# A change to a kernel

A Trainium2 kernel in Tile for eight cores. Each change is traced through the code before it is run; then its result is given, and at the end why.

## The inputs

From the reference program:

~~~python
kernel_name = 'mk_prb_d1_jaxref_r8_8176f8'
~~~

The reference program's inputs, by name, type and shape, before any split over the cores:

~~~text
L0_attn_h: bfloat16 [4, 512, 128]
L0_attn_Wq: bfloat16 [128, 1024]
L0_attn_Wk: bfloat16 [128, 1024]
L0_attn_Wv: bfloat16 [128, 1024]
L0_attn_Wo: bfloat16 [1024, 128]
L0_attn_gamma: bfloat16 [128]
L0_attn_beta: bfloat16 [128]
L0_ffn_router_w: bfloat16 [8, 128]
L0_ffn_gate_w: bfloat16 [8, 128, 256]
L0_ffn_gate_b: bfloat16 [8, 256]
L0_ffn_up_w: bfloat16 [8, 128, 256]
L0_ffn_up_b: bfloat16 [8, 256]
L0_ffn_down_w: bfloat16 [8, 256, 128]
L0_ffn_down_b: bfloat16 [8, 128]
~~~

## The kernel

This version passes the check below.

~~~python
import math
from concourse import bass, mybir
from concourse.libnrt import (
    PhysicalAddress,
    get_dma_mask_from_physical,
    logical_to_physical_core_id,
)
FP32 = mybir.dt.float32
BF16 = mybir.dt.bfloat16
U32 = mybir.dt.uint32
ACT = mybir.ActivationFunctionType
OP = mybir.AluOpType
AX = mybir.AxisListType
CORES = 8
P = 128
D = 128
NH = 8
DH = 64
TOK = 512
NE = 8
LN_EPS = 1e-5
WARM = 8
SUM_MAX = 2.0**60
SUM_MIN = 2.0**-60
L = D - 1
EVAC = (3, 5, 6, 7)
MANUAL = {mybir.EngineType.PE, mybir.EngineType.DVE, mybir.EngineType.Activation}
SCALE = 1.0 / math.sqrt(DH)
def input_shard_spec():
    return {
        "L0_attn_h": (("core_a", "core_b"), None, None),
    }
def _peer(arm, rank):
    logical = arm.logical - arm.logical % CORES + rank
    phys = logical_to_physical_core_id(logical, arm.node_id_4, trn_type="TRN2")
    return PhysicalAddress.from_phys(phys), get_dma_mask_from_physical(arm.pa.phys, phys)
def kernel(tc, ins, outs):
    from contextlib import ExitStack
    nc = tc.nc
    h = ins["L0_attn_h"]
    out = outs[0]
    groups = [list(range(CORES))]
    with ExitStack() as ctx:
        cp = ctx.enter_context(tc.sbuf_pool(name="const", bufs=1))
        fp = ctx.enter_context(tc.sbuf_pool(name="fall", bufs=2))
        wp = ctx.enter_context(tc.sbuf_pool(name="work", bufs=NE))
        dp = ctx.enter_context(tc.tile_pool(name="dram", bufs=1, space=bass.MemoryType.DRAM))
        sm = ctx.enter_context(tc.psum_pool(name="sm", bufs=2))
        scores_pool = ExitStack()
        big = scores_pool.enter_context(tc.psum_pool(name="big", bufs=3))
        x = cp.tile([P, 4, D], BF16, name="x")
        nc.sync.dma_start(
            out=x[:].rearrange("p (f n) d -> p f (n d)", n=2),
            in_=h[0, :, :].rearrange("(f p n) d -> p f (n d)", f=2, n=2),
        )
        wk = cp.tile([P, 512], BF16, name="wk")
        wq = cp.tile([P, 512], BF16, name="wq")
        wv = cp.tile([P, 512], BF16, name="wv")
        wo = cp.tile([P, 4, D], BF16, name="wo")
        hs = nc.sync.partition_id() % 2
        nc.sync.dma_start(out=wk[:], in_=ins["L0_attn_Wk"][:, bass.ds(hs * 512, 512)])
        nc.sync.dma_start(out=wq[:], in_=ins["L0_attn_Wq"][:, bass.ds(hs * 512, 512)])
        nc.sync.dma_start(out=wv[:], in_=ins["L0_attn_Wv"][:, bass.ds(hs * 512, 512)])
        rw = cp.tile([NE, D], BF16, name="rw")
        nc.sync.dma_start(out=rw[:], in_=ins["L0_ffn_router_w"][:, :])
        gw = cp.tile([P, NE, 256], BF16, name="gw")
        uw = cp.tile([P, NE, 256], BF16, name="uw")
        dw = cp.tile([P, NE, 2, D], BF16, name="dw")
        db = cp.tile([P, D], BF16, name="db")
        gam = cp.tile([P, D], BF16, name="gam")
        nc.sync.dma_start(out=wo[:], in_=ins["L0_attn_Wo"][bass.ds(hs * 512, 512), :].rearrange("(c p) d -> p c d", p=P))
        last = cp.tile([P, 2, NE, 256], BF16, name="last")
        for k, (w, n) in enumerate(((gw, "gate"), (uw, "up"))):
            nc.sync.dma_start(out=w[0:L, :, :], in_=ins[f"L0_ffn_{n}_w"][:, 0:L, :].rearrange("e d f -> d e f"))
            nc.sync.dma_start(out=w[L:D, :, :], in_=ins[f"L0_ffn_{n}_b"][:, :].unsqueeze(0))
        for k, n in enumerate(("gate", "up")):
            row = ins[f"L0_ffn_{n}_w"][:, L : L + 1, :].rearrange("e o f -> o e f")
            nc.sync.dma_start(out=last[0:L, k, :, :], in_=row.to_broadcast([L, NE, 256]))
        nc.sync.dma_start(out=dw[:], in_=ins["L0_ffn_down_w"].rearrange("e (p c) d -> p e c d", c=2))
        nc.sync.dma_start(out=gam[:], in_=ins["L0_attn_gamma"][:].partition_broadcast(P))
        nc.scalar.preload_act_table_set("natural_log_exp_and_others")
        with tc.manual_schedule(engines={mybir.EngineType.DVE}):
            ident = cp.tile([P, P], BF16, name="ident")
            nc.vector.memset(ident[:], 0.0)
            ones = cp.tile([P, TOK], BF16, name="ones")
            nc.vector.memset(ones[:], 1.0)
            eps = cp.tile([P, 1], FP32, name="eps")
            nc.vector.memset(eps[:], LN_EPS)
            mhalf = cp.tile([P, 2], FP32, name="mhalf")
            nc.vector.memset(mhalf[:], -0.5)
            hv = nc.vector.partition_id() % 2
        identf = cp.tile([P, P], FP32, name="identf")
        nc.gpsimd.affine_select(
            out=ident[:], in_=ident[:], compare_op=OP.not_equal, fill=1.0, base=0,
            pattern=[[-1, P]], channel_multiplier=1,
        )
        nc.gpsimd.memset(db[:], 0.0)
        nc.sync.dma_start(out=db[32:33, :], in_=ins["L0_attn_beta"][:].unsqueeze(0))
        xb = cp.tile([P, 256], BF16, name="xb")
        nc.sync.dma_start(out=xb[L:D, :], in_=ones[0:1, 0:256])
        nc.sync.dma_start(out=db[0:NE, :], in_=ins["L0_ffn_down_b"][:, :])
        hp = nc.gpsimd.partition_id() % 2
        vaug = cp.tile([P, 4, NH, DH + 1], BF16, name="vaug")
        iota = cp.tile([P, 2, NE], FP32, name="iota")
        recv = cp.tile([P, CORES, 2 * D], BF16, name="recv")
        prcv = cp.tile([P, 2 * D + 2], BF16, name="prcv")
        warm = big.tile([P, 2, TOK], FP32, name="big")
        for _ in range(WARM):
            nc.tensor.matmul(warm[:, 0, :], lhsT=ones[:, 0:P], rhs=ones[:], start=True, stop=True)
        xf = x[:].rearrange("p t d -> p (t d)")
        def tile_of(t):
            first = hv * 256 if t < 2 else 256 - hv * 256
            return xf[:, bass.ds(first + (t % 2) * D, D)]
        st = cp.tile([P, 4, 6], FP32, name="st")
        mv = cp.tile([P, 4, 3], FP32, name="mv")
        xn = cp.tile([P, 4, D], BF16, name="xn")
        xnT = cp.tile([P, TOK], BF16, name="xnT")
        rwT = cp.tile([P, NE], BF16, name="rwT")
        xT = cp.tile([P, 256], BF16, name="xT")
        xo = cp.tile([P, 2, D], BF16, name="xo")
        raw = cp.tile([P, 3, NE], FP32, name="raw")
        hident = cp.tile([P, P], BF16, name="hident")
        qT = cp.tile([P, 4, TOK], BF16, name="qT")
        kT = cp.tile([P, 4, TOK], BF16, name="kT")
        nc.gpsimd.tensor_copy(xo[:], x[:, bass.ds(hp * 2, 2), :])
        with tc.manual_schedule(engines=MANUAL):
            for hf in range(2):
                ts = slice(2 * hf, 2 * hf + 2)
                for t in (2 * hf, 2 * hf + 1):
                    nc.vector.bn_stats(st[:, t, :], tile_of(t))
                for t in (2 * hf, 2 * hf + 1):
                    nc.vector.bn_aggr(mv[:, t, 0:2], st[:, t, :])
                nc.scalar.activation(mv[:, ts, 2], mv[:, ts, 1], ACT.Ln, bias=eps[:, 0:1])
                nc.scalar.activation(mv[:, ts, 2], mv[:, ts, 2], ACT.Exp, scale=-0.5)
            for t in range(4):
                nc.vector.tensor_scalar(
                    xn[:, t, :], tile_of(t), mv[:, t, 0:1], mv[:, t, 2:3], OP.subtract, OP.mult
                )
            for hf in range(2):
                pt = sm.tile([P, 256], BF16, name="sm")
                for k, t in enumerate((2 * hf, 2 * hf + 1)):
                    nc.tensor.transpose(pt[:, k * P : (k + 1) * P], xn[:, t, :], ident[:])
                if hf == 0:
                    nc.scalar.copy(xnT[:, hf * 256 : (hf + 1) * 256], pt[:])
                else:
                    nc.vector.tensor_copy(xnT[:, hf * 256 : (hf + 1) * 256], pt[:])
            for i, (w, dst, hf) in enumerate(((wk, kT, 0), (wq, qT, 0), (wq, qT, 1), (wk, kT, 1))):
                cols = slice(hf * 256, hf * 256 + 256)
                quarter = big.tile([P, 2, TOK], FP32, name="big")[:, 0, 0:256] if i in (0, 1, 2) else sm.tile([P, 256], FP32, name="sm")[:]
                nc.tensor.matmul(quarter, lhsT=w[:, 0:P], rhs=xnT[:, cols], start=True, stop=True)
                if i == 0:
                    nc.scalar.copy(dst[:, 0, cols], quarter)
                else:
                    nc.vector.tensor_copy(dst[:, 0, cols], quarter)
                if i == 1:
                    prt = warm[:, 1, :].bitcast(BF16)[:, 0 : 256 + NE]
                    nc.tensor.transpose(prt[:, 256 : 256 + NE], rw[:], ident[0:NE, 0:NE])
                    for t in range(2):
                        nc.tensor.transpose(prt[:, t * P : (t + 1) * P], xo[:, t, :], ident[:])
                    nc.vector.tensor_copy(rwT[:], prt[:, 256 : 256 + NE])
                    nc.vector.tensor_copy(xT[:], prt[:, 0:256])
        mvo = mv[:, 0:2, :]
        xnTo = xnT[:, 0:256]
        nc.gpsimd.tensor_copy(identf[:], ident[:])
        nc.gpsimd.memset(vaug[:, :, :, DH : DH + 1], 1.0)
        for e in range(NE):
            nc.gpsimd.memset(iota[:, :, e], float(e))
        nc.gpsimd.tensor_scalar(hident[:], ident[:], 0.5, None, OP.mult)
        nc.gpsimd.memset(recv[:].bitcast(FP32), 0.0)
        lg = cp.tile([P, 2, NE], FP32, name="lg")
        top = cp.tile([P, 2, 8], FP32, name="top")
        idx = cp.tile([P, 2, 8], U32, name="idx")
        idxf = cp.tile([P, 2, 2], FP32, name="idxf")
        ex = cp.tile([P, 2, NE], FP32, name="ex")
        zs = cp.tile([P, 2], FP32, name="zs")
        m0 = cp.tile([P, 2, NE], FP32, name="m0")
        m1 = cp.tile([P, 2, NE], FP32, name="m1")
        pe = cp.tile([P, 2, NE], FP32, name="pe")
        ss = cp.tile([P, 2], FP32, name="ss")
        peT = cp.tile([P, 256], BF16, name="peT")
        nc.gpsimd.memset(peT[:], 0.0)
        nc.gpsimd.memset(peT[32:33, :], 1.0)
        pdr = dp.tile([NE, 256], BF16, name="pdr")
        pbc = cp.tile([P, NE, 256], BF16, name="pbc")
        xnp = cp.tile([P, NE, 256], BF16, name="xnp")
        def bc(ap):
            return ap.unsqueeze(2).to_broadcast([P, 2, NE])
        def router_logits():
            pl = warm[:, 0, 0 : 3 * NE].rearrange("p (n e) -> p n e", n=3)
            nc.tensor.matmul(pl[:, 2, :], lhsT=ones[:, 0:P], rhs=rwT[:], start=True, stop=True)
            for t in range(2):
                nc.tensor.matmul(
                    pl[:, t, :], lhsT=xT[:, t * P : (t + 1) * P], rhs=rwT[:], start=True, stop=True
                )
            nc.vector.tensor_copy(raw[:], pl)
        def router_top():
            nc.gpsimd.tensor_tensor(m0[:], raw[:, 2:3, :].to_broadcast([P, 2, NE]), bc(mvo[:, :, 0]), OP.mult)
            nc.gpsimd.tensor_tensor(lg[:], raw[:, 0:2, :], m0[:], OP.subtract)
            for t in range(2):
                nc.vector.max(top[:, t, :], lg[:, t, :])
            for t in range(2):
                nc.vector.max_index(idx[:, t, :], top[:, t, :], lg[:, t, :])
        def router_mask():
            nc.vector.tensor_copy(idxf[:], idx[:, :, 0:2])
            nc.vector.tensor_tensor(m0[:], iota[:], idxf[:, :, 0:1].to_broadcast([P, 2, NE]), OP.is_equal)
            nc.vector.tensor_tensor(m1[:], iota[:], idxf[:, :, 1:2].to_broadcast([P, 2, NE]), OP.is_equal)
            nc.gpsimd.tensor_tensor(lg[:], lg[:], bc(top[:, :, 0]), OP.subtract)
            nc.gpsimd.tensor_tensor(lg[:], lg[:], bc(mvo[:, :, 2]), OP.mult)
            nc.gpsimd.tensor_tensor(m0[:], m0[:], m1[:], OP.add)
        def router_exp():
            nc.scalar.activation(ex[:], lg[:], ACT.Exp)
        def router_probs():
            nc.gpsimd.tensor_tensor(pe[:], ex[:], m0[:], OP.mult)
            nc.vector.reduce_sum(zs[:], ex[:], axis=AX.X)
            nc.vector.reduce_sum(ss[:], pe[:], axis=AX.X)
        def router_scale():
            nc.vector.scalar_tensor_tensor(ss[:], zs[:], 1e-9, ss[:], OP.mult, OP.add)
            nc.vector.reciprocal(ss[:], ss[:])
            nc.gpsimd.tensor_tensor(pe[:], pe[:], bc(ss[:]), OP.mult)
        def router_spread():
            ppt = sm.tile([NE, 256], FP32, name="sm")
            for t in range(2):
                nc.tensor.transpose(ppt[:, t * P : (t + 1) * P], pe[:, t, :], identf[:])
            nc.vector.tensor_copy(peT[0:NE, :], ppt[:])
            nc.sync.dma_start(out=pdr[:], in_=peT[0:NE, :])
            for q in range(2):
                es = slice(q * 4, q * 4 + 4)
                nc.sync.dma_start(
                    out=pbc[:, es, :].rearrange("p e t -> p (e t)"),
                    in_=pdr[es, :].rearrange("e t -> (e t)").partition_broadcast(P),
                )
            nc.gpsimd.tensor_copy(xb[0:L, :], xnT[0:L, 0:256])
            for e in range(NE):
                nc.gpsimd.tensor_tensor(uw[0:L, e, :], uw[0:L, e, :], last[0:L, 1, e, :], OP.subtract)
            for e in range(NE):
                nc.gpsimd.tensor_tensor(xnp[:, e, :], xb[:], pbc[:, e, :], OP.mult)
        at = cp.tile([P, 4, NH * DH], BF16, name="at")
        atT = cp.tile([P, 4, TOK], BF16, name="atT")
        rinv = cp.tile([P, NH, 4], FP32, name="rinv")
        pts = [cp.tile([P, 4, 2, TOK], BF16, name=f"pt{c}") for c in range(4)]
        def scores_half(hf):
            ps = big.tile([P, 2, 2, 256], FP32, name="big")
            cols = slice(hf * 256, hf * 256 + 256)
            for jc in range(2):
                for k in range(2):
                    r = slice(k * DH, (k + 1) * DH)
                    nc.tensor.matmul(
                        ps[:, k, jc, :], lhsT=kT[r, 0, jc * P : (jc + 1) * P], rhs=qT[r, 0, cols],
                        start=True, stop=True,
                    )
            nc.scalar.activation(
                pts[0][:, 0:2, :, cols].rearrange("p j k i -> p k j i"), ps[:], ACT.Exp, scale=SCALE
            )
        def project(w, dst, c):
            pq = sm.tile([P, TOK], FP32, name="sm")
            nc.tensor.matmul(pq[:], lhsT=w[:, c * P : (c + 1) * P], rhs=xnT[:], start=True, stop=True)
            nc.vector.tensor_copy(dst[:, c, :], pq[:])
        def vproj(t):
            pv = sm.tile([P, TOK], FP32, name="sm")
            nc.tensor.matmul(pv[:], lhsT=xnT[:, t * P : (t + 1) * P], rhs=wv[:], start=True, stop=True)
            nc.vector.tensor_copy(vaug[:, t, :, 0:DH], pv[:].rearrange("p (n d) -> p n d", n=NH))
        def scores(c, jc):
            ps = big.tile([P, 2, TOK], FP32, name="big")
            for k in range(2):
                r = slice(k * DH, (k + 1) * DH)
                nc.tensor.matmul(
                    ps[:, k, :], lhsT=kT[r, c, jc * P : (jc + 1) * P], rhs=qT[r, c, :],
                    start=True, stop=True,
                )
            nc.scalar.activation(pts[c][:, jc, :, :], ps[:], ACT.Exp, scale=SCALE)
        pos = {}
        def pvmul(n, jcs=range(4)):
            c, k = divmod(n, 2)
            if 0 in jcs:
                pos[n] = sm.tile([P, 4, DH + 1], FP32, name="sm")
            po = pos[n]
            for jc in jcs:
                for it in range(4):
                    nc.tensor.matmul(
                        po[:, it, :], lhsT=pts[c][:, jc, k, it * P : (it + 1) * P], rhs=vaug[:, jc, n, :],
                        start=jc == 0 and it == 0, stop=jc == 3 and it == 3,
                    )
            if 3 in jcs:
                nc.vector.reciprocal(rinv[:, n, :], po[:, :, DH])
                nc.vector.tensor_mul(
                    at[:, :, n * DH : (n + 1) * DH], po[:, :, 0:DH],
                    rinv[:, n, :].unsqueeze(2).to_broadcast([P, 4, DH]),
                )
        def turn(c, pa=None):
            if pa is None:
                pa = sm.tile([P, TOK], BF16, name="sm")[:] if c == 0 else bank.tile([P, TOK], BF16, name="bank")[:]
            for it in range(4):
                nc.tensor.transpose(pa[:, it * P : (it + 1) * P], at[:, it, c * P : (c + 1) * P], ident[:])
            nc.vector.tensor_copy(atT[:, c, :], pa)
        hT = cp.tile([P, NE, 2, 256], BF16, name="hT")
        sgs, pus = {}, {}
        def gate_weights(q):
            es = slice(2 * q, 2 * q + 2)
            nc.vector.tensor_tensor(gw[0:L, es, :], gw[0:L, es, :], last[0:L, 0, es, :], OP.subtract)
        def gate(e):
            pg = bank.tile([P, 2, 256], FP32, name="bank")
            for c in range(2):
                nc.tensor.matmul(pg[:, c, :], lhsT=gw[:, e, c::2], rhs=xb[:], start=True, stop=True)
            sg = wp.tile([P, 2, 256], BF16, name="sg")
            nc.scalar.activation(sg[:], pg[:], ACT.Silu)
            sgs[e] = sg
        def first_gates():
            pg = big.tile([P, 2, TOK], FP32, name="big")
            for e in range(2):
                for c in range(2):
                    nc.tensor.matmul(
                        pg[:, e, c * 256 : (c + 1) * 256], lhsT=gw[:, e, c::2], rhs=xb[:], start=True, stop=True
                    )
            sg = wp.tile([P, 2, 2, 256], BF16, name="sg2")
            nc.scalar.activation(sg[:].rearrange("p e c t -> p e (c t)"), pg[:], ACT.Silu)
            for e in range(2):
                sgs[e] = sg[:, e, :, :]
        def up(e):
            pu = bank.tile([P, 2, 256], FP32, name="bank")
            for c in range(2):
                nc.tensor.matmul(pu[:, c, :], lhsT=uw[:, e, c::2], rhs=xnp[:, e, :], start=True, stop=True)
            pus[e] = pu
        def evac(e):
            su = wp.tile([P, 2, 256], BF16, name="su")
            nc.scalar.copy(su[:], pus[e][:])
            pus[e] = su
        def hidden(e, toks=slice(0, 256)):
            nc.vector.tensor_mul(hT[:, e, :, toks], pus[e][:, :, toks], sgs[e][:, :, toks])
        def down(e, ts=range(2)):
            for t in ts:
                for c in range(2):
                    nc.tensor.matmul(
                        pd[t], lhsT=hT[:, e, c, t * P : (t + 1) * P], rhs=dw[:, e, c, :],
                        start=False, stop=(e == NE - 1 and c == 1),
                    )
        good = cp.tile([P, 2], BF16, name="good")
        ext = cp.tile([P, 2], FP32, name="ext")
        flag = cp.tile([1, 1], U32, name="flag")
        def check_sums():
            sums = rinv[:].rearrange("p n t -> p (n t)")
            nc.vector.tensor_reduce(ext[:, 0:1], sums, axis=AX.X, op=OP.max)
            nc.vector.tensor_reduce(ext[:, 1:2], sums, axis=AX.X, op=OP.min)
            nc.vector.tensor_scalar(ext[:, 0:1], ext[:, 0:1], 1.0 / SUM_MIN, None, OP.is_le)
            nc.vector.scalar_tensor_tensor(
                good[:], ext[:, 1:2].to_broadcast([P, 2]), 1.0 / SUM_MAX, ext[:, 0:1].to_broadcast([P, 2]),
                OP.is_ge, OP.mult,
            )
        def count_sums():
            pc = bank.tile([P, 2], FP32, name="bank")
            nc.tensor.matmul(pc[:], lhsT=ones[:, 0:P], rhs=good[:], start=True, stop=True)
            nc.vector.tensor_copy(psend[:, 2 * D : 2 * D + 2], pc[:])
        psend = cp.tile([P, 2 * D + 2], BF16, name="psend")
        y = cp.tile([P, 2, D], FP32, name="y")
        with tc.manual_schedule(engines=MANUAL | {mybir.EngineType.Pool}):
            scores_half(0)
            router_logits()
            project(wk, kT, 1)
            scores_half(1)
            project(wq, qT, 1)
            scores(0, 2)
            vproj(0)
            router_top()
            scores(0, 3)
            vproj(1)
            router_mask()
            scores(1, 0)
            router_exp()
            project(wk, kT, 2)
            scores(1, 1)
            project(wq, qT, 2)
            scores(1, 2)
            vproj(2)
            vproj(3)
            router_probs()
            scores(1, 3)
            scores(2, 0)
            router_scale()
            pvmul(0)
            project(wk, kT, 3)
            scores(2, 1)
            router_spread()
            scores(2, 2)
            project(wq, qT, 3)
            pvmul(1)
            gate_weights(0)
            scores(2, 3)
            scores(3, 0)
            pvmul(2)
            gate_weights(1)
            pvmul(3)
            gate_weights(2)
            scores(3, 1)
            scores(3, 2)
            turn(0)
            gate_weights(3)
            scores(3, 3)
            nc.scalar.preload_act_table_set("silu_and_others")
            pvmul(4)
            first_gates()
            pvmul(5)
            scores_pool.close()
            bank = ctx.enter_context(tc.psum_pool(name="bank", bufs=6, reuse_waits="tile"))
            for _ in range(0):
                nc.tensor.matmul(bank.tile([P, 2], FP32, name="bank")[0:1, :], lhsT=ones[:, 0:1], rhs=good[:], start=True, stop=True)
            turn(1)
            pvmul(6, range(3))
            pvmul(7, range(3))
            pvmul(6, range(3, 4))
            pvmul(7, range(3, 4))
            turn(2)
            up(0)
            gate(2)
            check_sums()
            gate(3)
            turn(3)
            pw = sm.tile([P, 4, D], FP32, name="sm")
            for it in range(4):
                nc.tensor.matmul(
                    pw[:, it, :], lhsT=xnT[:, it * P : (it + 1) * P], rhs=hident[:], start=it == 0, stop=False
                )
            for c in range(4):
                if c == 2:
                    gate(4)
                if c == 3:
                    hidden(0)
                    count_sums()
                for it in range(4):
                    nc.tensor.matmul(
                        pw[:, it, :], lhsT=atT[:, c, it * P : (it + 1) * P], rhs=wo[:, c, :],
                        start=False, stop=(c == 3 and it == 3),
                    )
            nc.scalar.copy(psend[:, 0 : 2 * D], pw[:, 2:4, :].rearrange("p n d -> p (n d)"))
            up(1)
            gate(5)
            hidden(1)
        res = cp.tile([P, 2, D], BF16, name="res")
        st2 = cp.tile([P, 2, 6], FP32, name="st2")
        mv2 = cp.tile([P, 2, 2], FP32, name="mv2")
        rs2 = cp.tile([P, 2], FP32, name="rs2")
        w1 = cp.tile([P, 2, D], FP32, name="w1")
        def norm_stats():
            nc.vector.tensor_add(
                y[:], pw[:, 0:2, :], prcv[:, 0 : 2 * D].rearrange("p (n d) -> p n d", n=2)
            )
            nc.vector.tensor_tensor(flag[:], psend[0:1, 2 * D : 2 * D + 1], prcv[0:1, 2 * D : 2 * D + 1], OP.add)
            row_stats()
        def row_stats():
            for t in range(2):
                nc.vector.bn_stats(st2[:, t, :], y[:, t, :])
            for t in range(2):
                nc.vector.bn_aggr(mv2[:, t, :], st2[:, t, :])
            nc.gpsimd.tensor_scalar(rs2[:], mv2[:, :, 1], LN_EPS, None, OP.add)
            nc.gpsimd.tensor_tensor(rs2[:], rs2[:], mhalf[:], OP.pow)
        def norm_apply():
            for t in range(2):
                nc.vector.scalar_tensor_tensor(w1[:, t, :], y[:, t, :], mv2[:, t, 0:1], gam[:], OP.subtract, OP.mult)
        def attention_with_max():
            nc.gpsimd.tensor_copy(y[:], xn[:, 0:2, :])
            with tc.For_i(0, 8 * P, P, hint_engines=()) as c:
                cs = bass.ds(c, P)
                fw = fp.tile([P, 4, P], BF16, name="fw")
                for i, w in enumerate(("L0_attn_Wk", "L0_attn_Wq", "L0_attn_Wv")):
                    nc.sync.dma_start(out=fw[:, i, :], in_=ins[w][:, cs])
                nc.sync.dma_start(out=fw[:, 3, :], in_=ins["L0_attn_Wo"][cs, :])
                fk = fp.tile([P, TOK], BF16, name="fk")
                fq = fp.tile([P, 256], BF16, name="fq")
                fv = fp.tile([P, 4, P], BF16, name="fv")
                fa = fp.tile([P, 2, P], BF16, name="fa")
                pb = bank.tile([P, TOK], FP32, name="bank")
                pk, pq, ps, po = pb[:], pb[:, 0:256], pb[:], pb[:, 0:P]
                pv = pb[:].rearrange("p (t d) -> p t d", t=4)
                pt = pb[:].bitcast(BF16)[:, 0:TOK].rearrange("p (t d) -> p t d", t=4)
                nc.tensor.matmul(pk, lhsT=fw[:, 0, :], rhs=xnT[:], start=True, stop=True)
                nc.vector.tensor_copy(fk[:], pk)
                nc.tensor.matmul(pq, lhsT=fw[:, 1, :], rhs=xnTo, start=True, stop=True)
                nc.vector.tensor_copy(fq[:], pq)
                for t in range(4):
                    nc.tensor.matmul(
                        pv[:, t, :], lhsT=xnT[:, t * P : (t + 1) * P], rhs=fw[:, 2, :], start=True, stop=True
                    )
                nc.vector.tensor_copy(fv[:], pv)
                for k in range(2):
                    r = slice(k * DH, (k + 1) * DH)
                    for t in range(2):
                        nc.tensor.matmul(
                            ps, lhsT=fq[r, t * P : (t + 1) * P], rhs=fk[r, :], start=True, stop=True
                        )
                        fm = fp.tile([P, 3], FP32, name="fm")
                        nc.vector.tensor_reduce(fm[:, 0:1], ps, axis=AX.X, op=OP.max)
                        nc.vector.tensor_scalar(fm[:, 1:2], fm[:, 0:1], -SCALE, None, OP.mult)
                        fe = fp.tile([P, TOK], BF16, name="fe")
                        nc.scalar.activation(
                            fe[:], ps, ACT.Exp, bias=fm[:, 1:2], scale=SCALE, accum_out=fm[:, 2:3]
                        )
                        nc.vector.reciprocal(fm[:, 2:3], fm[:, 2:3])
                        for j in range(4):
                            nc.tensor.transpose(pt[:, j, :], fe[:, j * P : (j + 1) * P], ident[:])
                        ft = fp.tile([P, 4, P], BF16, name="ft")
                        nc.vector.tensor_copy(ft[:], pt)
                        for j in range(4):
                            nc.tensor.matmul(po[:, 0:DH], lhsT=ft[:, j, :], rhs=fv[:, j, r], start=j == 0, stop=j == 3)
                        nc.vector.tensor_scalar(fa[:, t, r], po[:, 0:DH], fm[:, 2:3], None, OP.mult)
                for t in range(2):
                    nc.tensor.transpose(pt[:, 0, :], fa[:, t, :], ident[:])
                    ft = fp.tile([P, P], BF16, name="ft")
                    nc.vector.tensor_copy(ft[:], pt[:, 0, :])
                    nc.tensor.matmul(po, lhsT=ft[:], rhs=fw[:, 3, :], start=True, stop=True)
                    nc.vector.tensor_add(y[:, t, :], y[:, t, :], po)
            row_stats()
            norm_apply()
        with tc.collective(replica_groups=groups, shared_outs=[prcv[:], recv[:]], sems=3) as cc:
            s_pair, s_near, s_far = cc.sems
            for arm in tc.SwitchCoreId([mybir.EngineType.Pool], n=512):
                rank = arm.logical % CORES
                pa_, mask = _peer(arm, rank ^ 1)
                cc.remote_dma(
                    prcv[:], psend[:], remote_sem=s_pair, pid=pa_.pnc, routing_id=pa_.rid, dma_engine_mask=mask
                )
            cc.wait_inc(s_pair, 16, acquire=[prcv[:]])
            pd = [sm.tile([P, D], FP32, name="sm")[:], bank.tile([P, D], FP32, name="bank")[:]]
            with tc.manual_schedule(engines=MANUAL):
                for t in range(2):
                    nc.tensor.matmul(pd[t], lhsT=ident[:], rhs=xo[:, t, :], start=True, stop=False)
                    nc.tensor.matmul(pd[t], lhsT=peT[:, t * P : (t + 1) * P], rhs=db[:], start=False, stop=False)
                up(2)
                gate(6)
                up(3)
                evac(3)
                gate(7)
                down(0)
                hidden(2)
                down(1)
                norm_stats()
                up(4)
                up(5)
                evac(5)
                hidden(3)
                down(2)
                up(6)
                evac(6)
                hidden(4)
                norm_apply()
                up(7)
                evac(7)
                down(3)
                down(4)
                hidden(5)
                hidden(6)
                down(5)
                safe = nc.values_load(flag[0:1, 0:1], min_val=0, max_val=2 * P)
                down(6)
                for t in range(2):
                    hidden(7, slice(t * P, t * P + P))
                    down(7, (t,))
                with tc.If(safe < 2 * P, preferred_fallthrough_block=False):
                    attention_with_max()
                for t in range(2):
                    nc.vector.scalar_tensor_tensor(res[:, t, :], w1[:, t, :], rs2[:, t : t + 1], pd[t], OP.mult, OP.add)
            for arm in tc.SwitchCoreId([mybir.EngineType.Pool], n=512):
                rank = arm.logical % CORES
                if rank == 0:
                    cc.wait_inc(s_near, 16 * 3, acquire=[recv[:, 1:4, :]])
                    cc.wait_inc(s_far, 8 * 4, acquire=[recv[:, 4:8, :]])
                else:
                    pa_, mask = _peer(arm, 0)
                    cc.remote_dma(
                        recv[:, rank, :], res[:].rearrange("p n d -> p (n d)"), remote_sem=s_near if rank < 4 else s_far,
                        pid=pa_.pnc, routing_id=pa_.rid, dma_engine_mask=mask,
                    )
        rows = out[:, :, :].flatten_outer_dims().rearrange("(r p n) d -> p r (n d)", p=P, n=2)
        nc.scalar.dma_start(out=rows[:, 0, :], in_=res[:].rearrange("p n d -> p (n d)"))
        nc.sync.dma_start(out=rows[:, 1:4, :], in_=recv[:, 1:4, :])
        nc.scalar.dma_start(out=rows[:, 4:8, :], in_=recv[:, 4:8, :])
~~~

## The check

Each version is built for the chip and then run in the instruction-level simulator with its race detector on. The run must end, and the outputs must be finite and agree with the reference within bounds. A version can fail by a data race, a semaphore race, a deadlock, NaN or inf, wrong values, a read of memory that it has not written, or a refusal by the build. The simulator fills memory that was never written with NaN and refuses most reads of bytes that still belong to an earlier tile. Tile gives a tile its slot at its first write; tiles of one tag take their slots in the order in which the code first writes them, while other ready work may be reordered; a deadlock over slots is found when the kernel is built. The race detector takes semaphore waits and drains, with what follows from them, as order. Queue order serves between TensorE's matmuls and transposes, except in the row-tile case below; on another engine it does not order a compute instruction's write after an earlier compute instruction's read, whatever the distance. It also counts as data races, when nothing orders them, two engines on one PSUM bank and 32-partition quadrant, reads included; two matmuls from different row tiles of one tiling mode into one bank and quadrant; and two Pool instructions in which different Q7 cores both read or both write the same 16 partitions, the cores being counted from each operand's start partition. A wait on an engine's compute instruction covers its earlier compute instructions. Most reads of SBUF or PSUM bytes last written under another tensor's name are refused, padding included.

## Change 1, to the kernel above

~~~diff
--- before.py
+++ after.py
@@ -400,7 +400,7 @@
             pvmul(5)
             scores_pool.close()
             bank = ctx.enter_context(tc.psum_pool(name="bank", bufs=6, reuse_waits="tile"))
-            for _ in range(0):
+            for _ in range(2):
                 nc.tensor.matmul(bank.tile([P, 2], FP32, name="bank")[0:1, :], lhsT=ones[:, 0:1], rhs=good[:], start=True, stop=True)
             turn(1)
             pvmul(6, range(3))
~~~

### Trace

1. The diff has one hunk. `for _ in range(0):` becomes `for _ in range(2):`, so a body that never ran is now traced twice. Each trip asks for a new `bank.tile([P, 2], FP32, name="bank")`, takes its `[0:1, :]`, and issues a TensorE matmul with `lhsT=ones[:, 0:1]` and `rhs=good[:]`. Touched: tag "bank" (6 slots), PSUM partition 0 columns 0 and 1 of two banks, and the SBUF tiles `ones` and `good`.

2. Operand shapes. `ones` is `[P, TOK]` BF16, so `ones[:, 0:1]` is K=128, M=1. `good` is `[P, 2]` BF16, so K=128, N=2. The output is `[1, 2]` FP32 in PSUM at partition 0. Both inputs sit in SBUF and start at partition 0, the dtypes match, and N=2 is far below 512. `count_sums` uses the same `rhs=good[:]` with M=128. The operands are legal for TensorE.

3. PSUM space. "sm" has 2 slots of one 2 KiB bank. "big" had 3 slots of `[P, 2, TOK]` FP32, 4 KiB, so 6 banks. "bank" has 6 slots of 2 KiB after `scores_pool.close()`. 2 + 6 = 8 banks, as before, because a `[P, 2]` tile pads to one bank and `gate` already takes the whole 2 KiB. No growth.

4. Could the slot rotation deadlock? First writes under "bank" now run: dummy 1, dummy 2, `turn(1)`, `turn(2)`, `up(0)`, `gate(2)`, `gate(3)`, `turn(3)`, `gate(4)`, `count_sums`. Each dummy has exactly one accessor, its own matmul, so its release depends on nothing later in the "bank" sequence. The seventh tile can reuse dummy 1's slot at once. The long holder `pus[0]` ends at `hidden(0)`, whose other operand comes from `first_gates`, already issued. No cycle comes from the slots themselves.

5. Bank handover from "big". The dummies may land on banks that held `scores(3, ...)`, `first_gates` or `warm`. The waits that `turn(1)` and the next bank tiles would take for those readers are taken by the dummies' matmuls instead. Tile generates these waits per tile, and the later users of a dummy's bank follow a TensorE write. `start=True` clears that bank's bits in quadrant 0 only, and no accumulation group is open there: `pvmul(4)` and `pvmul(5)` accumulate in "sm" banks. Nothing is lost there.

6. Who writes `ones` before this read? `nc.vector.memset(ones[:], 1.0)`, early in the kernel, over all of `[P, TOK]`. The stationary operand is sound.

7. Who writes `good` before this read? The tile is made by `good = cp.tile([P, 2], BF16, name="good")`, which writes nothing. Its only writer is in `check_sums`: `nc.vector.scalar_tensor_tensor(good[:], ext[:, 1:2]...)`. That function is called after `gate(2)`, below `turn(1)`, `pvmul(6, ...)`, `pvmul(7, ...)`, `turn(2)` and `up(0)`. The dummy matmuls stand above all of these. No DMA, memset or Pool instruction names `good` elsewhere.

8. Could scheduling put the write first? The loop is inside `tc.manual_schedule(engines=MANUAL | {mybir.EngineType.Pool})`, so PE and DVE keep code order. Dependencies are recorded as traced: at the dummy there is no earlier write for a read-after-write wait, and the later write in `check_sums` becomes a write-after-read that waits for the dummy. Moreover the write needs `ext`, reduced from all of `rinv`, whose n=6 and n=7 parts come from `pvmul(6)` and `pvmul(7)`, whose matmuls follow the dummies on TensorE. The read therefore precedes the write on every schedule.

9. What does the read find? `good` lives in a bufs=1 pool under its own name, so no earlier tile of that tag filled it. All 128 partitions by 2 BF16 values are unwritten: the simulator has NaN there, or bytes still belonging to something else. The matmul's result is read by nobody, so NaN would not travel to `psend` or `out`; the unwritten read itself is the fault. A tile takes its slot at its first write, so the build could instead object to a read with no slot; the printed lines do not show such a builder check.

10. Weighing. Shapes, banks, slot rotation and accumulation bits hold. The read of `good` ahead of its sole writer is certain and comes at the first dummy matmul, before any output exists. An output NaN is unlikely because the product is discarded, and a data race is less fitting because the later write is ordered after the read. The forecast is a failure as a read of memory never written, with a build refusal as the lesser alternative.

Verdict before the run: it reads memory that it has not written, or goes out of bounds (chance of passing: 4 in 100).

### Result

The version read memory that it had not written, or went out of bounds.

~~~text
concourse.bass_interp.WorkerFailure: Worker process crashed during simulation: 1 (exit code 1), 2 (exit code 1), 3 (exit code 1), 4 (exit code 1), 5 (exit code 1), 6 (exit code 1), 7 (exit code 1), 8 (exit code 1)
Worker 1 raised RuntimeError: Attempt to read data for sbuf tensor good_269 (id: 60) accessed memory that's uninitialized
(The other workers' errors are in this exception's `raised`, and on stderr.)
~~~

## Trying a fix

Steps 7 and 9 found it: sbuf tensor good_269, which worker 1 names, is `good`, read by the dummies before `check_sums` writes it. The repair needs an initialised [P, 2] BF16 operand; `ones[:, 0:2]` keeps both matmuls in place. `count_sums` reads `good` late enough.

~~~diff
--- before.py
+++ after.py
@@ -402,5 +402,5 @@
             bank = ctx.enter_context(tc.psum_pool(name="bank", bufs=6, reuse_waits="tile"))
             for _ in range(2):
-                nc.tensor.matmul(bank.tile([P, 2], FP32, name="bank")[0:1, :], lhsT=ones[:, 0:1], rhs=good[:], start=True, stop=True)
+                nc.tensor.matmul(bank.tile([P, 2], FP32, name="bank")[0:1, :], lhsT=ones[:, 0:1], rhs=ones[:, 0:2], start=True, stop=True)
             turn(1)
             pvmul(6, range(3))
~~~

The early memset fills all of `ones`, and the warm-up matmuls already read it, so both operands are initialised. Shapes, dtypes and the space total stay the same. What remains is the bank handover that the first fault hid: two unread tiles take slots and the old readers' waits. Later writers of those banks are TensorE instructions behind the dummies, and each dummy frees its slot at once, so a race or a slot deadlock is unlikely. Chance of passing: 91 in 100.

The patched version passed the check.

The run confirms that an initialised operand is enough and that the bank handover holds in the simulator; it was not run on a chip. The patch cures the fault: both matmuls stay on TensorE at the same place and add no wait on `check_sums`. What it gives up is `good` as the operand of the two dummies, whose products nothing reads; `count_sums` still uses `good`.

## Why change 1 failed

The check's own rule decides: a version can fail by a read of memory that it has not written, and a discarded product does not excuse a matmul's operand. In the passing kernel `range(0)` kept the line from ever being traced, so its early read did not exist.

On a chip the two matmuls would multiply stale SBUF bytes into partition 0, columns 0 and 1, of bank tiles that nothing reads. By the PSUM page `start=True` clears bits and not data, and the next matmuls or transposes there overwrite. So the outputs would likely be unharmed and only the checker objects; not run.

The trace in hindsight. The forecast was right and by the true cause; steps 7 and 8 decided it. The first result settles the doubts left in steps 9 and 10: the build accepted a tile read before its first write, the simulator raised the refusal, and the message says uninitialized, not bytes of another tile. The patched version passed with both dummies in place, which bears out steps 3 to 5: 2 + 6 = 8 banks, no deadlock over slots, and no race where "bank" takes over from "big".

To carry over. When a change turns on a dormant loop or moves a read earlier, find the operand's writers and check that they stand before the read in the code and cover all that it reads; a discarded result does not excuse an unwritten operand.
